# A change to a kernel

A Trainium2 kernel in Tile for eight cores. Each change is traced through the code before it is run; then its result is given, and at the end why.

## The inputs

From the reference program:

~~~python
kernel_name = 'mk_conv_attn_hybrid_d2_conv_nhwc384_r4_f24f1f'
~~~

The reference program's inputs, by name, type and shape, before any split over the cores:

~~~text
x: bfloat16 [32, 16, 16, 96]
L0_conv_w_qkv: bfloat16 [96, 288]
L0_conv_b_qkv: bfloat16 [288]
L0_conv_w_proj: bfloat16 [96, 96]
L0_conv_b_proj: bfloat16 [96]
L1_attn_qkv_w: bfloat16 [96, 288]
L1_attn_qkv_b: bfloat16 [288]
L1_attn_proj_w: bfloat16 [96, 96]
L1_attn_proj_b: bfloat16 [96]
L1_attn_lambda_k1: bfloat16 [12, 8]
L1_attn_lambda_v1: bfloat16 [12, 8]
L1_attn_lambda_k2: bfloat16 [12, 8]
L1_attn_lambda_v2: bfloat16 [12, 8]
L1_ffn_gate_w: bfloat16 [96, 4]
L1_ffn_gate_b: bfloat16 [4]
L1_ffn_w1: bfloat16 [4, 96, 384]
L1_ffn_b1: bfloat16 [4, 384]
L1_ffn_w2: bfloat16 [4, 384, 96]
L1_ffn_b2: bfloat16 [4, 96]
~~~

## The kernel

This version passes the check below. Parts that the changes do not touch are left out, as marked.

~~~python
import math
from contextlib import ExitStack
import numpy as np
import ml_dtypes
import concourse.bass as bass
import concourse.tile as tile
from concourse import mybir
from concourse.libnrt import ArmIdentity
from concourse.kernels.custom_comms.operand import get_peer_info
F32 = mybir.dt.float32
BF16 = mybir.dt.bfloat16
I32 = mybir.dt.int32
AF = mybir.ActivationFunctionType
OP = mybir.AluOpType
AX = mybir.AxisListType
PSUM = bass.MemoryType.PSUM
C = 96
NH = 12
HD = 8
NE = 4
HID = 384
SCALE = HD ** -0.5
LAMBDA_INIT = 0.8 - 0.6 * math.exp(-0.3 * (2 - 1))
_PA = {ArmIdentity(k, n=128).logical: ArmIdentity(k, n=128).pa for k in range(128)}
NCH = 2
# ... lines 26 to 33 stand in the diff
        self.root, self.ops, self.alloc, self.pool, self.real = root or self, ops, alloc, pool, None
    def __getitem__(self, k):
        return Lazy(self.root, self.ops + (("__getitem__", (k,), {}),))
    def rearrange(self, *a, **k):
        return Lazy(self.root, self.ops + (("rearrange", a, k),))
    def broadcast_to(self, *a):
        return Lazy(self.root, self.ops + (("broadcast_to", a, {}),))
    def resolve(self):
        r = self.root
        if r.real is None:
            r.real = r.alloc()
        v = r.real
        for name, a, k in self.ops:
            v = getattr(v, name)(*a, **k)
# ... lines 48 to 53 stand in the diff
    for d in ap.shape[1:]:
        n *= d
    return n
def _mask(ap):
    dims = list(ap.ap)
    row = dims[0][0]
    offs = [ap.offset % row]
    for st, n in dims[1:-1]:
        offs = [o + st * i for o in offs for i in range(n)] if st else offs
    st, n = dims[-1] if len(dims) > 1 else (1, 1)
    m = 0
    for o in offs:
        if st in (0, 1):
            m |= ((1 << (n if st else 1)) - 1) << o
        else:
            for i in range(n):
# ... lines 70 to 83 stand in the diff
        return n * 0.833 + 52 + 60 * (hasattr(kw.get("scale"), "ap") + hasattr(kw.get("bias"), "ap"))
    if eng == "gpsimd":
        return 350 + 160 * n if kw.get("op") == OP.pow else 200 + 1.2 * n
    if name == "bn_stats":
        return 165
    if name == "bn_aggr":
        return 75
    if name == "reciprocal":
        return 60 + 6.5 * n
    if name == "tensor_reduce":
        return 85 if not isinstance(ins[0], Lazy) else 150
    if name == "scalar_tensor_tensor":
        return 70 + 1.04 * n + (60 if hasattr(kw.get("scalar"), "ap") and n > 8 else 0)
    if psum or out.dtype == F32:
        return 65 + 1.04 * n + (120 if kw.get("scalar2") is not None and n > 8 else 0) - (0.54 * n if name == "tensor_copy" and n == 256 else 0)
# ... lines 99 to 105 stand in the diff
        return getattr(self.nc, k)
    def add(self, eng, name, a, kw, prio=0):
        op = Op()
        op.eng, op.name, op.a, op.kw, op.prio = eng, name, a, kw, prio
        outs_, ins_ = [], []
        for i, v in enumerate(a):
            if isinstance(v, Lazy) or hasattr(v, "ap"):
                (outs_ if i == 0 else ins_).append(v)
        for k, v in kw.items():
# ... lines 115 to 121 stand in the diff
        if eng == "tensor" and name == "matmul" and not kw.get("start"):
            op.acc = True
        self.ops.append(op)
        return op
    def deps(self):
        hist = {}
        for i, op in enumerate(self.ops):
            op.i, op.pre = i, set()
            for acc, isw in [(x, False) for x in op.r] + [(x, True) for x in op.w]:
                t, m = acc
                for j, m2, w2 in hist.get(t, ()):
                    if j == i or not (isw or w2):
                        continue
                    if m is None:
# ... lines 136 to 141 left out
        for op in self.ops:
            for j in op.pre:
                self.ops[j].succ.append(op.i)
    def schedule(self, avail, ready, caps, rng=None, noise=0.0):
        ops = self.ops
        n = len(ops)
        pri = [0.0] * n
        for op in reversed(ops):
            best = op.prio
            for s in op.succ:
                lat = 0 if op.eng == ops[s].eng == "tensor" else ENG_LAT[op.eng]
                best = max(best, pri[s] + lat)
            pri[op.i] = best + op.dur
        if rng is not None:
# ... lines 156 to 158 left out
        left = [len(op.pre) for op in ops]
        uses = {}
        for op in ops:
# ... lines 162 to 167 left out
        at = [0.0] * n
# ... lines 169 to 173 left out
        while cand:
# ... lines 175 to 193 left out
            _, i, t = best
# ... lines 195 to 223 left out
    def best(self, avail, ready, caps, tries, seed=1):
# ... lines 225 to 232 left out
    def emit(self, i):
        op = self.ops[i]
        real = lambda v: v.resolve() if isinstance(v, Lazy) else v
        getattr(getattr(self.nc, op.eng), op.name)(*[real(v) for v in op.a], **{k: real(v) for k, v in op.kw.items()})
class EngineProxy:
    def __init__(self, rec, eng):
        self.rec, self.eng = rec, eng
    def __getattr__(self, name):
        real = getattr(getattr(self.rec.nc, self.eng), name)
        if not self.rec.on or name in ("dma_start",):
            return real
        return lambda *a, **kw: self.rec.add(self.eng, name, a, kw)
def input_shard_spec():
    return {"x": (("core_a", "core_b", "hbm"), None, None, None)}
def _consts():
    f = np.zeros((128, 96 * 3 + 4 + 24), np.float32)
    i = np.arange(96)
    same = (i[:, None] // HD) == (i[None, :] // HD)
# ... lines 251 to 254 left out
    for hh in range(4):
        f[:96, 288 + hh] = ((i // HD) % 4) == hh
# ... lines 257 to 259 left out
    for im in range(2):
        for w in range(2):
            for r in range(8):
                for u in range(2):
                    for hh in range(2):
                        p = ((im * 16 + w * 8 + r) * 2 + u) * 2 + hh
                        q = ((im * 2 + w) * 2 + u) * 16 + r * 2 + hh
# ... lines 267 to 274 left out
def kernel(tc, ins, outs):
    nc = Recorder(tc.nc)
    out = outs[0]
    fc_np, bc_np = _consts()
    fc_d = nc.inline_tensor(fc_np, name="fconst")
    bc_d = nc.inline_tensor(bc_np, name="bconst")
# ... lines 281 to 287 stand in the diff
        bc = cst.tile([128, 386], BF16, name="bc")
        nc.sync.dma_start(out=bc[:], in_=bc_d[:, :])
        ident, permx, permo, ind = bc[:, 0:128], bc[:, 128:256], bc[:, 256:384], bc[:, 384:386]
        fc = cst.tile([128, 316], F32, name="fc")
        nc.scalar.dma_start(out=fc[:], in_=fc_d[:, :])
        gmask, bones, ggrp = fc[0:96, 0:96], fc[0:96, 96:192], fc[0:96, 192:288]
        hmask, selm = fc[0:96, 288:292], fc[0:24, 292:316]
        nc.scalar.preload_act_table_set("natural_log_exp_and_others")
        wq0 = cst.tile([96, 288], BF16, name="wq0")
        nc.sync.dma_start(out=wq0[:], in_=ins["L0_conv_w_qkv"][:, :])
        ws = [cst.tile([97, 2, 288], BF16, name=f"ws{c}") for c in range(NCH)]
        for c in range(NCH):
            nc.gpsimd.dma_start(out=ws[c][96:97], in_=ins["L0_conv_b_qkv"][None, None, :].broadcast_to([1, 2, 288]))
        wp0 = cst.tile([97, 96], BF16, name="wp0")
        nc.sync.dma_start(out=wp0[0:96, :], in_=ins["L0_conv_w_proj"][:, :])
        nc.sync.dma_start(out=wp0[96:97, :], in_=ins["L0_conv_b_proj"][None, :])
        lqkv = cst.tile([97, 288], BF16, name="lqkv")
        nc.sync.dma_start(out=lqkv[0:96, :], in_=ins["L1_attn_qkv_w"][:, :])
# ... lines 306 to 325 stand in the diff
        ebase = cst.tile([128, 4, NE], F32, name="ebase")
        nc.vector.memset(ebase[:], math.e)
        wtile = cst.tile([128, 256], BF16, name="wtile")
        nc.vector.memset(wtile[:].bitcast(F32), ONE2)
        def one_row(eng, t):
            eng.memset(t.bitcast(F32), ONE2)
        one_row(nc.vector, ones[:])
# ... lines 333 to 343 stand in the diff
        for c in range(NCH):
            nc.gpsimd.dma_start(out=t1[c][96:97], in_=ins["L1_attn_proj_b"][None, None, :].broadcast_to([1, 2, 96]))
        nc.sync.dma_start(out=gw[0:96, :], in_=ins["L1_ffn_gate_w"][:, :])
        nc.sync.dma_start(out=gw[96:97, :], in_=ins["L1_ffn_gate_b"][None, :])
        nc.sync.dma_start(out=w1[0:96, :, :], in_=ins["L1_ffn_w1"].rearrange("e d h -> d e h"))
        nc.gpsimd.dma_start(out=w1[96:97, :, :], in_=ins["L1_ffn_b1"][None, :, :])
        nc.gpsimd.dma_start(out=w2[:], in_=ins["L1_ffn_w2"].rearrange("e h d -> (e h) d").rearrange("(n p) d -> p n d", p=128))
        nc.gpsimd.memset(b2blk[:], 0.0)
        for j in range(4):
# ... lines 353 to 365 stand in the diff
            nc.gpsimd.tensor_tensor(out=lprod[:], in0=lam[:, 0:4:2], in1=lam[:, 1:4:2], op=OP.mult)
            ps = mm()
            nc.tensor.matmul(ps[0:96, 0:2], lhsT=bones, rhs=lprod[:], start=True, stop=True)
            lexp = cst.tile([96, 2], F32, name="lexp")
            nc.scalar.activation(lexp[:], ps[0:96, 0:2], AF.Exp)
            lsc = cst.tile([96, 1], F32, name="lsc")
            nc.gpsimd.tensor_tensor(out=lsc[:], in0=lexp[:, 0:1], in1=lexp[:, 1:2], op=OP.subtract)
# ... lines 373 to 385 stand in the diff
            else:
                yield
                nc.scalar.activation(rs[:], mv[:, :, 1], AF.Ln, bias=eps[:, 0:1])
# ... lines 389 to 397 stand in the diff
                    nc.vector.tensor_scalar(out=xh[j][:], in0=src[j], scalar1=mv[:, j, 0:1], scalar2=rs[:, j:j + 1],
                                            op0=OP.subtract, op1=OP.mult)
                else:
                    nc.scalar.activation(xh[j][:], src[j], AF.Identity, bias=nb[:, j - 2:j - 1], scale=rs[:, j:j + 1])
            for j in range(4):
                nc.tensor.transpose(pt[j // 2][0:96, (j % 2) * 128:(j % 2 + 1) * 128], xh[j][:], ident)
            yield
            for half in range(2):
                o_ = xT[0:96, half * 2:half * 2 + 2, :].rearrange("p j t -> p (j t)")
                if half == 0 or late:
                    nc.vector.tensor_copy(out=o_, in_=pt[half][0:96, 0:256])
                else:
                    nc.scalar.copy(out=o_, in_=pt[half][0:96, 0:256])
            yield
        def prep(c, mm):
            x = x_tm[c]
            xsq = wk.tile([128, 4, C], BF16, name=f"xsq{c}")
            nc.scalar.activation(xsq[:, 0:2], x[:, 0:2], AF.Square)
            nc.vector.tensor_tensor(out=xsq[:, 2:4], in0=x[:, 2:4], in1=x[:, 2:4], op=OP.mult)
# ... lines 417 to 432 left out
            for i in range(2):
                nc.vector.scalar_tensor_tensor(out=gv[:, i:i + 1], in0=gg[:, i:i + 1], scalar=gg[:, i:i + 1], in1=gg[:, 2 + i:3 + i], op0=OP.mult, op1=OP.add)
            nc.vector.tensor_scalar(out=gv[:], in0=gv[:], scalar1=0.0, scalar2=-1e-5, op0=OP.min, op1=OP.add)
# ... lines 436 to 440 left out
            nc.scalar.activation(grs[:], gv[:], AF.Ln, scale=-1.0)
            nc.scalar.activation(grs[:], grs[:], AF.Exp, scale=-0.5)
            nc.scalar.activation(xo[1], ptv[:, 1], AF.Identity, bias=gg[:, 1:2])
            yield
            pq, pk = [], []
            for i in range(2):
                nc.vector.tensor_scalar(out=ws[c][0:96, i, :], in0=wq0[:], scalar1=grs[:, i:i + 1], scalar2=None, op0=OP.mult)
            for i in range(2):
                xi = xn[c][:, i * 256:(i + 1) * 256]
                pq.append(mm())
                nc.tensor.matmul(pq[i][0:96, 0:256], lhsT=ws[c][:, i, 0:96], rhs=xi, start=True, stop=True)
                pk.append(mm())
                nc.tensor.matmul(pk[i][0:96, 0:256], lhsT=ws[c][:, i, 96:192], rhs=xi, start=True, stop=True)
            pv = mm()
            for i in range(2):
                for w in range(2):
                    nc.tensor.matmul(pv[:, (i * 2 + w) * 96:(i * 2 + w + 1) * 96], lhsT=xn[c][:, i * 256 + w * 128:i * 256 + (w + 1) * 128],
# ... lines 458 to 522 stand in the diff
            yield
# ... lines 524 to 547 stand in the diff
                nc.scalar.activation(ex[half][:], pkv[half][:, 0:384], AF.Exp)
            pq = mm()
            nc.tensor.matmul(pq[0:96, :], lhsT=lqkv[:, 0:96], rhs=xT[:].rearrange("p j t -> p (j t)"), start=True, stop=True)
            yield
            nc.scalar.copy(out=qa[c][0:96].rearrange("p j t -> p (j t)"), in_=pq[0:96, :])
            for half in range(2):
                nc.vector.tensor_scalar(out=ex[half][:], in0=ex[half][:], scalar1=1.0, scalar2=None, op0=OP.min)
# ... lines 555 to 566 stand in the diff
                    nc.tensor.matmul(pa[0:96, 0:96], lhsT=fk[c][i * 64:(i + 1) * 64, j, 96:192], rhs=fk[c][i * 64:(i + 1) * 64, j, 0:96],
                                     start=(j == 0), stop=(j == 3))
                nc.vector.tensor_tensor(out=ag[:, i, :], in0=pa[0:96, 0:96], in1=gm[:], op=OP.mult)
            yield
            pt1 = mm()
            for i in range(2):
                nc.tensor.matmul(pt1[0:96, i * 96:(i + 1) * 96], lhsT=ag[:, i, :], rhs=wp1[:], start=True, stop=True)
            t1o = t1[c][0:96].rearrange("p i n -> p (i n)")
            if late:
                nc.vector.tensor_copy(out=t1o, in_=pt1[0:96, 0:192])
            else:
                nc.scalar.copy(out=t1o, in_=pt1[0:96, 0:192])
            yield
            for b, js in split:
                for j in js:
                    for i in range(2):
                        nc.tensor.matmul(src[j][i * 64:(i + 1) * 64, :], lhsT=qa[c][:, j, i * 64:(i + 1) * 64],
                                         rhs=t1[c][:, i, :], start=False, stop=(j == js[-1]))
            yield from layernorm(src, c, "f", xfT[c], mm, sl, late)
            for b, js in split:
                x2h = x2s[c][:, js[0]:js[-1] + 1, :].rearrange("p j c -> p (j c)")
                if late:
                    nc.vector.tensor_copy(out=x2h, in_=b[:, 0:len(js) * 96])
                else:
                    nc.scalar.copy(out=x2h, in_=b[:, 0:len(js) * 96])
            pgt = mm()
# ... lines 593 to 602 stand in the diff
            rank = wk.tile([128, 4, 4], F32, name=f"rank{c}")
            cmp = wk.tile([128, 4, 4, 4], F32, name=f"cmp{c}")
            nc.gpsimd.memset(cmp[:], 0.0)
            for e in range(NE):
                if e > 0:
                    nc.vector.tensor_tensor(out=cmp[:, :, e, 0:e], in0=s_[:, :, 0:e], in1=s_[:, :, e:e + 1].broadcast_to([128, 4, e]), op=OP.is_ge)
                if e < NE - 1:
                    nc.vector.tensor_tensor(out=cmp[:, :, e, e + 1:4], in0=s_[:, :, e + 1:4], in1=s_[:, :, e:e + 1].broadcast_to([128, 4, 3 - e]), op=OP.is_gt)
            nc.vector.tensor_reduce(rank[:], cmp[:], axis=AX.X, op=OP.add)
            gk = wk.tile([128, 4, 4], F32, name=f"gk{c}")
            nc.vector.scalar_tensor_tensor(out=gk[:], in0=rank[:], scalar=2.0, in1=g_[:], op0=OP.is_lt, op1=OP.mult)
            zs = wk.tile([128, 4, 2], F32, name=f"zs{c}")
            nc.vector.tensor_reduce(zs[:, :, 0:1], g_[:], axis=AX.X, op=OP.add)
            nc.vector.tensor_reduce(zs[:, :, 1:2], gk[:], axis=AX.X, op=OP.add)
            den = wk.tile([128, 4, 1], F32, name=f"den{c}")
            nc.vector.scalar_tensor_tensor(out=den[:, :, 0], in0=zs[:, :, 0], scalar=1e-9, in1=zs[:, :, 1], op0=OP.mult, op1=OP.add)
            nc.vector.reciprocal(den[:], den[:])
            nc.vector.tensor_tensor(out=gates[c][:], in0=gk[:], in1=den[:].broadcast_to([128, 4, 4]), op=OP.mult)
# ... lines 621 to 628 left out
            x2 = x2s[c][:].rearrange("p j c -> p (j c)")
            nc.vector.tensor_tensor(out=x2, in0=pgb[:, 0:384], in1=x2, op=OP.add)
# ... lines 631 to 634 left out
        def drain(g):
            for _ in g:
                pass
        recv = wk.tile([128, 8, NCH, 384], BF16, name="recv")
        mine = [wk.tile([128, 4, C], BF16, name=f"mine{c}") for c in range(NCH)]
        with ExitStack() as st:
            st.enter_context(tc.manual_schedule(engines=ORDERED))
            p1 = st.enter_context(tc.tile_pool(name="p1", bufs=4, space=PSUM, reuse_waits="tile"))
            early = st.enter_context(ExitStack())
# ... lines 644 to 647 left out
                return pool.tile([128, 512], F32, name="bank")
            def lazy(kind, alloc):
                def get(dt=F32):
                    def real():
                        t = alloc(z.slot)
                        return t[:] if dt == F32 else t[:].bitcast(BF16)
                    z = Lazy(alloc=real, pool=kind)
                    return z
                return get
            def warm(n):
                for _ in range(n):
                    tc.nc.tensor.matmul(wps[:, 0:256], lhsT=ident, rhs=bc[:, 0:256], start=True, stop=True)
            def run(sched, hooks=(), heat=True):
                score, order, start, eng_t, slots = sched
                for x, j in slots.items():
                    x.slot = j
                hooks = sorted(hooks, key=lambda x: x[0])
                pe = None
                for i in order:
                    while hooks and start[i] >= hooks[0][0]:
# ... lines 668 to 675 stand in the diff
                    h[1]()
                nc.ops = []
            nc.on = True
            mm = lazy("m", lambda k: bank(p1 if k < 4 else p2))
            drain(prep(0, mm))
            drain(prep(1, mm))
# ... lines 682 to 688 stand in the diff
            nc.gpsimd.tensor_scalar(out=good[:, 1, :], in0=rf, scalar1=1.0 / LIMIT, scalar2=None, op0=OP.is_ge)
            pb = mm()
# ... lines 691 to 719 stand in the diff
            with tc.nc.allow_low_precision("a flag"):
                run(sched, [(max(sched[3].values()) - 2500, load)])
            rv = box["rv"]
            nc.on = False
            turn = [0]
            def mm(dt=F32):
                turn[0] += 1
# ... lines 727 to 738 stand in the diff
            nc.on = True
            m1 = lazy("m", lambda k: bank(p1))
            mbig = lazy("big", lambda k: big.tile([128, 4, 256], F32, name="big"))
            def hidden(c, q, e):
                hp = mbig()
                for k in range(3):
                    nc.tensor.matmul(hp[:, k, :], lhsT=w1[:, e, k * 128:(k + 1) * 128], rhs=xfT[c][:, q * 2:q * 2 + 2, :].rearrange("p j t -> p (j t)"),
# ... lines 746 to 748 left out
            def combine(c, q, e):
                h, py = hs[c, q, e], m1()
                x2 = x2s[c][:, q * 2:q * 2 + 2, :]
                dst = mine[c][:, q * 2:q * 2 + 2, :] if e == NE - 1 else x2
# ... lines 753 to 757 left out
                if c == 0:
                    yg = wk.tile([128, 2, C], F32, name=f"yg{q}{e}")
                    nc.vector.tensor_tensor(out=yg[:], in0=py[:, 0:192].rearrange("p (j d) -> p j d", j=2), in1=g.broadcast_to([128, 2, C]), op=OP.mult)
                    nc.gpsimd.tensor_tensor(out=dst, in0=x2, in1=yg[:], op=OP.add)
                else:
# ... lines 763 to 768 stand in the diff
            for c in range(NCH):
                for q in range(2):
                    for e in range(NE):
                        hidden(c, q, e)
                    for e in range(NE):
                        combine(c, q, e)
# ... lines 775 to 782 stand in the diff
        pieces = [(0, slice(0, 384)), (1, slice(0, 192)), (1, slice(192, 384))]
        with tc.collective(replica_groups=[list(range(8))], shared_outs=[recv[:]], sems=len(pieces)) as cc:
            for arm in tc.SwitchCoreId([mybir.EngineType.Pool, mybir.EngineType.SP], n=128):
                rank = arm.logical % 8
                root = arm.logical - rank
                if rank == 0:
                    cc.wait_entry_barrier(synchronizes=[recv[:]])
                    for k, (c, cols) in enumerate(pieces):
                        cc.wait_inc(cc.sems[k], sum(_inc(root + r, root) for r in range(1, 8)), acquire=[recv[:, 1:8, c, cols]])
                        nc.sync.dma_start(out=ov[c, :, 0, cols], in_=mine[c][:].rearrange("p j c -> p (j c)")[:, cols])
                        nc.sync.dma_start(out=ov[c, :, 1:8, cols], in_=recv[:, 1:8, c, cols])
                else:
                    peer = get_peer_info(_PA[arm.logical], _PA[root])
                    for k, (c, cols) in enumerate(pieces):
                        cc.remote_dma(recv[:, rank, c, cols], mine[c][:].rearrange("p j c -> p (j c)")[:, cols], remote_sem=cc.sems[k],
                                      pid=peer.peer_pid, routing_id=peer.peer_routing_id, dma_engine_mask=peer.peer_dma_mask)
def _inc(src, dst):
    return bin(get_peer_info(_PA[src], _PA[dst]).peer_dma_mask).count("1")
~~~

## The check

Each version is built for the chip and then run in the instruction-level simulator with its race detector on. The run must end, and the outputs must be finite and agree with the reference within bounds. A version can fail by a data race, a semaphore race, a deadlock, NaN or inf, wrong values, a read of memory that it has not written, or a refusal by the build. The simulator fills memory that was never written with NaN and refuses most reads of bytes that still belong to an earlier tile. Tile gives a tile its slot at its first write; tiles of one tag take their slots in the order in which the code first writes them, while other ready work may be reordered; a deadlock over slots is found when the kernel is built. The race detector takes semaphore waits and drains, with what follows from them, as order. Queue order serves between TensorE's matmuls and transposes, except in the row-tile case below; on another engine it does not order a compute instruction's write after an earlier compute instruction's read, whatever the distance. It also counts as data races, when nothing orders them, two engines on one PSUM bank and 32-partition quadrant, reads included; two matmuls from different row tiles of one tiling mode into one bank and quadrant; and two Pool instructions in which different Q7 cores both read or both write the same 16 partitions, the cores being counted from each operand's start partition. A wait on an engine's compute instruction covers its earlier compute instructions. Most reads of SBUF or PSUM bytes last written under another tensor's name are refused, padding included.

## Change 1, to the kernel above

~~~diff
--- before.py
+++ after.py
@@ -26,8 +26,7 @@
 T = 512
 GREED = 0.1
 TRIES = 100
-LOG = True
-LIMIT = 1e30
+LIMIT = 1e-30
 ONE2 = 1.0019378662109375
 class Lazy:
     def __init__(self, root=None, ops=(), alloc=None, pool=None):
@@ -48,6 +47,16 @@
         return v
 class Op:
     pass
+class Sel:
+    def __init__(self, tile_, n=1):
+        self.ap, self.n = tile_[:], n
+    def __getitem__(self, k):
+        if isinstance(k, int):
+            return self.ap[:, k] if self.n == 1 else self.ap[:, k * self.n:(k + 1) * self.n]
+        v = self.ap[:, bass.ds(k * self.n, self.n)]
+        return v.squeeze() if self.n == 1 else v
+def _tag(k):
+    return k if isinstance(k, int) else "d"
 ENG_LAT = {"tensor": 200, "scalar": 170, "vector": 130, "gpsimd": 160}
 def _size(ap):
     n = 1
@@ -70,14 +79,17 @@
                 m |= 1 << (o + st * i)
     p0 = ap.offset // row
     return p0, p0 + dims[0][1], m
-def _cost(eng, name, out, ins, kw, views):
+def _cost(eng, name, out, ins, kw, views, clock):
     big = [_size(v) for v in views] or [1]
     if eng == "tensor":
         rhs = kw.get("rhs")
         if name == "transpose":
-            return 128 * 0.5 + 8
-        n = _size(rhs)
-        return n * 0.5 * (4 if rhs.dtype == F32 else 1) + 8
+            return 128 * clock
+        k, m = kw["lhsT"].shape[0], _size(kw["lhsT"])
+        n = max(_size(rhs), m) * clock * (4 if rhs.dtype == F32 else 1)
+        if m <= 64 or k <= 64:
+            n /= 4 if m <= 64 and k <= 64 else 2
+        return 21 if _size(rhs) == 18 else n
     n = _size(out) if not isinstance(out, Lazy) else max(big)
     psum = any(isinstance(v, Lazy) for v in ins)
     if eng == "scalar":
@@ -99,7 +111,7 @@
     return 65 + 0.52 * n
 class Recorder:
     def __init__(self, nc):
-        self.nc, self.ops, self.on = nc, [], False
+        self.nc, self.ops, self.on, self.clock = nc, [], False, 0.83
         for e in ("tensor", "vector", "scalar", "gpsimd"):
             setattr(self, e, EngineProxy(self, e))
     def __getattr__(self, k):
@@ -115,7 +127,7 @@
             if isinstance(v, Lazy) or hasattr(v, "ap"):
                 (outs_ if k == "out" else ins_).append(v)
         views = [v for v in outs_ + ins_ if not isinstance(v, Lazy)]
-        op.dur = _cost(eng, name, outs_[0], ins_, kw, views) if outs_ else 1283
+        op.dur = _cost(eng, name, outs_[0], ins_, kw, views, self.clock) if outs_ else 1283
         op.w = [(v.root, None) if isinstance(v, Lazy) else (v.name, _mask(v)) for v in outs_]
         op.r = [(v.root, None) if isinstance(v, Lazy) else (v.name, _mask(v)) for v in ins_]
         op.tiles = [t for t, m in op.w + op.r if m is None]
@@ -281,7 +293,7 @@
     with ExitStack() as es:
         cst = es.enter_context(tc.tile_pool(name="cst", bufs=1))
         wk = es.enter_context(tc.tile_pool(name="wk", bufs=1))
-        x_tm = [wk.tile([128, 4, C], BF16, name=f"x_tm{c}") for c in range(NCH)]
+        x_tm = Sel(wk.tile([128, NCH, 4, C], BF16, name="x_tm"))
         xv = ins["x"].rearrange("(c i) h (w j) d -> c (i h w) (j d)", c=NCH, j=4)
         nc.sync.dma_start(out=x_tm[0][:].rearrange("p j c -> p (j c)"), in_=xv[0])
         nc.scalar.dma_start(out=x_tm[1][:].rearrange("p j c -> p (j c)"), in_=xv[1])
@@ -306,20 +318,28 @@
         nc.sync.dma_start(out=lqkv[96:97, :], in_=ins["L1_attn_qkv_b"][None, :])
         lam = cst.tile([96, 4], BF16, name="lam")
         wp1 = cst.tile([96, 96], BF16, name="wp1")
-        t1 = [cst.tile([97, 2, 96], BF16, name=f"t1{c}") for c in range(NCH)]
+        t1 = Sel(wk.tile([97, NCH, 2, 96], BF16, name="t1"))
         gw = cst.tile([97, NE], BF16, name="gw")
         w1 = cst.tile([97, NE, HID], BF16, name="w1")
         w2 = cst.tile([128, NE * 3, C], BF16, name="w2")
         b2blk = cst.tile([16, 4, C], BF16, name="b2blk")
         eps = cst.tile([128, 1], F32, name="eps")
         ones = cst.tile([128, 64], BF16, name="ones")
-        vflat = [wk.tile([128, 4 * NH * 18], BF16, name=f"vbd{c}") for c in range(NCH)]
-        vbd = [t[:].rearrange("p (g h u e) -> p g h u e", g=4, h=NH, u=2) for t in vflat]
+        vflat = wk.tile([128, 4 * 2 * NH * 18], BF16, name="vbd")
+        vbd = Sel(vflat[:].rearrange("p (g w h u e) -> p g w h u e", g=4, w=2, h=NH, u=2))
         xn = [wk.tile([97, T], BF16, name=f"xn{c}") for c in range(NCH)]
-        oT = [wk.tile([97, 4, 128], BF16, name=f"oT{c}") for c in range(NCH)]
-        xaT = [wk.tile([97, 4, 128], BF16, name=f"xaT{c}") for c in range(NCH)]
-        xfT = [wk.tile([97, 4, 128], BF16, name=f"xfT{c}") for c in range(NCH)]
-        qa = [wk.tile([97, 4, 128], BF16, name=f"qa{c}") for c in range(NCH)]
+        oT = Sel(wk.tile([97, NCH, 4, 128], BF16, name="oT"))
+        oS = wk.tile([96, 4, 4, 64], BF16, name="oS")
+        oC = wk.tile([97, 4, 128], BF16, name="oC")
+        xS = wk.tile([128, 4, C], BF16, name="xS")
+        qS, kS = (wk.tile([96, 256], BF16, name=n) for n in ("qS", "kS"))
+        qxS = wk.tile([96, 4, 256], BF16, name="qxS")
+        vS = wk.tile([128, 2, NH, 2, 9], BF16, name="vS")
+        rcS = wk.tile([128, NH, 2], F32, name="rcS")
+        nc.gpsimd.memset(oC[96:97].rearrange("p j t -> p (j t)").bitcast(F32), ONE2)
+        xaT = Sel(wk.tile([97, NCH, 4, 128], BF16, name="xaT"))
+        xfT = Sel(wk.tile([97, NCH, 4, 128], BF16, name="xfT"))
+        qa = Sel(wk.tile([97, NCH, 4, 128], BF16, name="qa"))
         nc.vector.memset(eps[:], 1e-5)
         mhalf = cst.tile([128, 4], F32, name="mhalf")
         nc.vector.memset(mhalf[:], -0.5)
@@ -333,11 +353,11 @@
         for c in range(NCH):
             one_row(nc.vector, xn[c][96:97, :])
         for c in range(NCH):
-            nc.vector.memset(vflat[c][:].bitcast(F32), 0.0)
+            nc.vector.memset(vflat[:, c * 864:(c + 1) * 864].bitcast(F32), 0.0)
             for u in range(2):
-                nc.vector.memset(vbd[c][u * 64:(u + 1) * 64, :, :, u, 8:9], 1.0)
-        for t in (oT[0], xaT[0], oT[1], xaT[1], qa[0], qa[1], xfT[0], xfT[1]):
-            one_row(nc.gpsimd, t[96:97].rearrange("p j t -> p (j t)"))
+                nc.vector.memset(vbd.ap[u * 64:(u + 1) * 64, c * 2:c * 2 + 2, :, :, u, 8:9].rearrange("p g w h e -> p (g w h) e"), 1.0)
+        for t in (oT, xaT, qa, xfT):
+            one_row(nc.gpsimd, t.ap[96:97].rearrange("p a b c -> p (a b c)"))
         for k, nme in enumerate(("k1", "v1", "k2", "v2")):
             nc.sync.dma_start(out=lam[:, k:k + 1], in_=ins["L1_attn_lambda_" + nme].rearrange("h (d o) -> (h d) o", o=1))
         nc.sync.dma_start(out=wp1[:], in_=ins["L1_attn_proj_w"][:, :])
@@ -353,13 +373,13 @@
             nc.gpsimd.dma_start(out=b2blk[j * 4:(j + 1) * 4, j, :], in_=ins["L1_ffn_b2"][:, :])
         gm = cst.tile([96, 96], F32, name="gm")
         rcs = wk.tile([128, 4, NH, 2], F32, name="rcs")
-        x2s = [wk.tile([128, 4, C], F32, name=f"x2_{c}") for c in range(NCH)]
-        qT = [wk.tile([96, T], BF16, name=f"qT{c}") for c in range(NCH)]
-        kT = [wk.tile([96, T], BF16, name=f"kT{c}") for c in range(NCH)]
-        qx = [wk.tile([96, 4, T], BF16, name=f"qx{c}") for c in range(NCH)]
-        sc = [wk.tile([128, 4, NE], F32, name=f"sc{c}") for c in range(NCH)]
+        x2s = Sel(wk.tile([128, NCH, 4, C], F32, name="x2s"))
+        qT = Sel(wk.tile([96, 4, 256], BF16, name="qT"))
+        kT = Sel(wk.tile([96, 4, 256], BF16, name="kT"))
+        qx = Sel(wk.tile([96, 4, 4, 256], BF16, name="qx"))
+        sc = Sel(wk.tile([128, NCH, 4, NE], F32, name="sc"))
         vare = wk.tile([128, 4], F32, name="vare")
-        ge = [wk.tile([128, 4, NE], F32, name=f"ge{c}") for c in range(NCH)]
+        ge = Sel(wk.tile([128, NCH, 4, NE], F32, name="ge"))
         gates = [wk.tile([128, 4, NE], F32, name=f"gt{c}") for c in range(NCH)]
         def setup(mm):
             lprod = cst.tile([96, 2], F32, name="lprod")
@@ -373,13 +393,13 @@
             nc.gpsimd.tensor_scalar(out=lsc[:], in0=lsc[:], scalar1=-SCALE, scalar2=SCALE * (1.0 - LAMBDA_INIT), op0=OP.mult, op1=OP.add)
             nc.gpsimd.tensor_scalar(out=gm[:], in0=gmask, scalar1=lsc[:, 0:1], scalar2=None, op0=OP.mult)
         def layernorm(src, c, nm, xT, mm, sl, late=False):
-            st = wk.tile([128, 4, 6], F32, name=f"{nm}st{c}{sl}")
-            mv = wk.tile([128, 4, 2], F32, name=f"{nm}mv{c}{sl}")
+            st = wk.tile([128, 4, 6], F32, name=f"{nm}st{_tag(c)}{sl}")
+            mv = wk.tile([128, 4, 2], F32, name=f"{nm}mv{_tag(c)}{sl}")
             for j in range(4):
                 nc.vector.bn_stats(st[:, j, :], src[j])
             for j in range(4):
                 nc.vector.bn_aggr(mv[:, j, :], st[:, j, :])
-            rs = wk.tile([128, 4], F32, name=f"{nm}rs{c}{sl}")
+            rs = wk.tile([128, 4], F32, name=f"{nm}rs{_tag(c)}{sl}")
             if late:
                 nc.vector.tensor_scalar(out=vare[:], in0=mv[:, :, 1], scalar1=1e-5, scalar2=None, op0=OP.add)
                 nc.gpsimd.tensor_tensor(out=rs[:], in0=vare[:], in1=mhalf[:], op=OP.pow)
@@ -389,9 +409,9 @@
                 nc.scalar.activation(rs[:], rs[:], AF.Exp, scale=-0.5)
             yield
             if not late:
-                nb = wk.tile([128, 2], F32, name=f"{nm}nb{c}{sl}")
+                nb = wk.tile([128, 2], F32, name=f"{nm}nb{_tag(c)}{sl}")
                 nc.vector.scalar_tensor_tensor(out=nb[:], in0=mv[:, 2:4, 0], scalar=-1.0, in1=rs[:, 2:4], op0=OP.mult, op1=OP.mult)
-            xh = [wk.tile([128, C], BF16, name=f"{nm}xh{c}{j}{sl}") for j in range(4)]
+            xh = [wk.tile([128, C], BF16, name=f"{nm}xh{_tag(c)}{j}{sl}") for j in range(4)]
             pt = [mm(BF16) for _ in range(2)]
             for j in ((0, 1, 2, 3) if late else (0, 2, 1, 3)):
                 if j < 2 or late:
@@ -458,65 +478,67 @@
                                      rhs=ws[c][:, i, 192:288], start=True, stop=True)
             yield
             for i in range(2):
-                cols = slice(i * 256, (i + 1) * 256)
-                nc.scalar.activation(qT[c][:, cols], pq[i][0:96, 0:256], AF.Copy, scale=SCALE)
-                nc.scalar.copy(out=kT[c][:, cols], in_=pk[i][0:96, 0:256])
+                im = c * 2 + i
+                nc.scalar.activation(qT[im], pq[i][0:96, 0:256], AF.Copy, scale=SCALE)
+                nc.scalar.copy(out=kT[im], in_=pk[i][0:96, 0:256])
                 for hh in range(4):
-                    eng = nc.gpsimd if hh == 3 else nc.vector
-                    eng.tensor_scalar(out=qx[c][:, hh, cols], in0=qT[c][:, cols], scalar1=hmask[:, hh:hh + 1], scalar2=None, op0=OP.mult)
+                    nc.vector.tensor_scalar(out=qx[im][:, hh], in0=qT[im], scalar1=hmask[:, hh:hh + 1], scalar2=None, op0=OP.mult)
                 yield
             for u in range(2):
-                o_ = vbd[c][u * 64:(u + 1) * 64, :, :, u, 0:8]
+                o_ = vbd.ap[u * 64:(u + 1) * 64, c * 2:c * 2 + 2, :, :, u, 0:8].rearrange("p g w h d -> p (g w) h d")
                 i_ = pv[u * 64:(u + 1) * 64, 0:384].rearrange("p (g h d) -> p g h d", g=4, h=NH)
                 nc.vector.tensor_copy(out=o_, in_=i_)
             yield
-        def win(i, fn):
+        def at(im):
+            return qT[im], kT[im], qx[im], vbd[im]
+        def win(fn):
             for w in range(2):
                 for u in range(2):
-                    fn(u, w, i * 256 + (w * 2 + u) * 64)
-        def rowmax(c, i, mm):
-            kx = wk.tile([96, 4, 256], BF16, name=f"kx{c}{i}")
+                    fn(u, w, slice((w * 2 + u) * 64, (w * 2 + u + 1) * 64))
+        def rowmax(src, mm):
+            q, k_, _, _ = src
+            kx = wk.tile([96, 4, 256], BF16, name="kx")
             for hh in range(4):
-                nc.vector.tensor_scalar(out=kx[:, hh, :], in0=kT[c][:, i * 256:(i + 1) * 256], scalar1=hmask[:, hh:hh + 1], scalar2=None, op0=OP.mult)
-            mrow = wk.tile([24, 24, 128], BF16, name=f"mrow{c}{i}")
-            mx = wk.tile([128, 3, 8], BF16, name=f"mx{c}{i}")
+                nc.vector.tensor_scalar(out=kx[:, hh, :], in0=k_, scalar1=hmask[:, hh:hh + 1], scalar2=None, op0=OP.mult)
+            mrow = wk.tile([24, 24, 128], BF16, name="mrow")
+            mx = wk.tile([128, 3, 8], BF16, name="mx")
             for g in range(3):
                 s = mm()
-                win(i, lambda u, w, t0: nc.tensor.matmul(
-                    s[u * 64:(u + 1) * 64, w * 256:(w + 1) * 256], lhsT=qT[c][g * 32:(g + 1) * 32, t0:t0 + 64],
-                    rhs=kx[g * 32:(g + 1) * 32, :, t0 - i * 256:t0 - i * 256 + 64], start=True, stop=True))
-                nc.vector.tensor_reduce(mx[:, g, :], s[:].rearrange("p (h s) -> p h s", s=64), axis=AX.X, op=OP.max)
+                win(lambda u, w, t: nc.tensor.matmul(
+                    s[u * 64:(u + 1) * 64, w * 256:(w + 1) * 256], lhsT=q[g * 32:(g + 1) * 32, t],
+                    rhs=kx[g * 32:(g + 1) * 32, :, t], start=True, stop=True))
+                nc.vector.tensor_reduce(mx[:, g, :], s.rearrange("p (h s) -> p h s", s=64), axis=AX.X, op=OP.max)
             pm = mm(BF16)
             nc.tensor.transpose(pm[0:24, 0:128], mx[:].rearrange("p g h -> p (g h)"), ident)
-            mT = wk.tile([24, 128], BF16, name=f"mT{c}{i}")
+            mT = wk.tile([24, 128], BF16, name="mT")
             nc.vector.tensor_copy(out=mT[:], in_=pm[0:24, 0:128])
             for k in range(24):
                 nc.vector.tensor_scalar(out=mrow[:, k, :], in0=mT[:], scalar1=selm[:, k:k + 1], scalar2=None, op0=OP.mult)
             return mrow
-        def scores(c, i, mm, sl=""):
-            mrow = rowmax(c, i, mm) if sl else None
-            p = wk.tile([128, 3, 2, 4, 64], BF16, name=f"p{c}{i}{sl}")
+        def scores(src, mm, sl=""):
+            mrow = rowmax(src, mm) if sl else None
+            _, k_, qm, _ = src
+            p = wk.tile([128, 3, 2, 4, 64], BF16, name=f"p{sl}{len(nc.ops)}")
             for g in range(3):
                 s = mm()
-                win(i, lambda u, w, t0: nc.tensor.matmul(
-                    s[u * 64:(u + 1) * 64, w * 256:(w + 1) * 256], lhsT=kT[c][g * 32:(g + 1) * 32, t0:t0 + 64],
-                    rhs=qx[c][g * 32:(g + 1) * 32, :, t0:t0 + 64], start=True, stop=not sl))
                 if sl:
                     for u in range(2):
                         nc.tensor.matmul(s[u * 64:(u + 1) * 64, :], lhsT=ones[0:24, 0:64],
-                                         rhs=mrow[:, g * 8:(g + 1) * 8, u * 64:(u + 1) * 64], start=False, stop=True)
-                nc.scalar.activation(p[:, g].rearrange("p w h t -> p (w h t)"), s[:], AF.Exp)
+                                         rhs=mrow[:, g * 8:(g + 1) * 8, u * 64:(u + 1) * 64], start=True, stop=False)
+                win(lambda u, w, t: nc.tensor.matmul(
+                    s[u * 64:(u + 1) * 64, w * 256:(w + 1) * 256], lhsT=k_[g * 32:(g + 1) * 32, t],
+                    rhs=qm[g * 32:(g + 1) * 32, :, t], start=not sl, stop=not sl or w == 1))
+                nc.scalar.activation(p[:, g].rearrange("p w h t -> p (w h t)"), s[:], AF.Exp, scale=1.0 if sl else 0.3)
             return p
-        def values(c, i, p, mm, sl=""):
+        def values(src, o_, rc, p, mm, sl=""):
             po = mm()
             for h in range(NH):
                 for w in range(2):
                     nc.tensor.matmul(po[w * 64:(w + 1) * 64, h * 18:h * 18 + 18], lhsT=p[:, h // 4, w, h % 4, :],
-                                     rhs=vbd[c][:, i * 2 + w, h, :, :], start=True, stop=True)
+                                     rhs=src[3][:, w, h, :, :], start=True, stop=True)
             pov = po[:, 0:216].rearrange("p (h u e) -> p h u e", u=2, e=9)
-            rc = rcs[:, c * 2 + i]
             nc.vector.reciprocal(rc, pov[:, :, :, 8])
-            o = [wk.tile([128, C], BF16, name=f"o{c}{i}{u}{sl}") for u in range(2)]
+            o = [wk.tile([128, C], BF16, name=f"o{u}{sl}{len(nc.ops)}") for u in range(2)]
             for u in range(2):
                 nc.vector.tensor_tensor(out=o[u][:].rearrange("p (h d) -> p h d", d=8), in0=pov[:, :, u, 0:8],
                                         in1=rc[:, :, u:u + 1].broadcast_to([128, NH, 8]), op=OP.mult)
@@ -524,24 +546,23 @@
             pt = mm(BF16)
             for u in range(2):
                 nc.tensor.transpose(pt[0:96, u * 128:(u + 1) * 128], o[u][:], permo)
-            o_ = oT[c][0:96, :, i * 64:(i + 1) * 64].rearrange("q j (r u h) -> q j r u h", u=2, h=2)
+            o_ = o_.rearrange("q j (r u h) -> q j r u h", u=2, h=2)
             i_ = pt[0:96, 0:256].rearrange("q (u j r h) -> q j r u h", u=2, j=4, h=2)
             nc.vector.tensor_copy(out=o_, in_=i_)
             yield
-        def proj(c, out_j, stop):
-            x = x_tm[c]
+        def proj(x, o, out_j, stop):
             for ps, js in out_j:
                 nc.tensor.matmul(ps[:, 0:len(js) * 96], lhsT=ident, rhs=x[:, js[0]:js[-1] + 1, :].rearrange("p j c -> p (j c)"), start=True, stop=False)
                 for k, j in enumerate(js):
-                    nc.tensor.matmul(ps[:, k * 96:(k + 1) * 96], lhsT=oT[c][:, j, :], rhs=wp0[:], start=False, stop=stop and j == js[-1])
-        fk = [wk.tile([128, 4, 192], BF16, name=f"fk{c}") for c in range(NCH)]
-        def tail_a(c, mm, sl=""):
+                    nc.tensor.matmul(ps[:, k * 96:(k + 1) * 96], lhsT=o[:, j, :], rhs=wp0[:], start=False, stop=stop and j == js[-1])
+        fk = Sel(wk.tile([128, NCH, 4, 192], BF16, name="fk"))
+        def tail_a(c, mm, sl="", src=None):
             px = [mm(), mm()]
-            proj(c, [(px[0], (0, 1)), (px[1], (2, 3))], True)
+            proj(*(src or (x_tm[c], oT[c])), [(px[0], (0, 1)), (px[1], (2, 3))], True)
             xT = xaT[c]
             yield from layernorm([px[j // 2][:, (j % 2) * 96:(j % 2 + 1) * 96] for j in range(4)], c, "a", xT, mm, sl)
             pkv = [mm() for _ in range(2)]
-            ex = [wk.tile([128, 384], BF16, name=f"ex{c}{half}{sl}") for half in range(2)]
+            ex = [wk.tile([128, 384], BF16, name=f"ex{_tag(c)}{half}{sl}") for half in range(2)]
             for half in range(2):
                 for jj in range(2):
                     nc.tensor.matmul(pkv[half][:, jj * 192:(jj + 1) * 192], lhsT=xT[:, half * 2 + jj, :], rhs=lqkv[:, 96:288], start=True, stop=True)
@@ -555,12 +576,12 @@
                 nc.vector.scalar_tensor_tensor(out=fk[c][:, half * 2:half * 2 + 2, :].rearrange("p j n -> p (j n)"), in0=pkv[half][:, 0:384],
                                                scalar=0.0, in1=ex[half][:], op0=OP.max, op1=OP.add)
             yield
-        def tail_b(c, mm, sl="", late=False):
+        def tail_b(c, mm, sl="", late=False, src=None):
             px = [mm()] if late else [mm(), mm()]
             split = [(px[0], (0, 1, 2, 3))] if late else [(px[0], (0, 1)), (px[1], (2, 3))]
+            proj(*(src or (x_tm[c], oT[c])), split, False)
             src = [b[:, k * 96:(k + 1) * 96] for b, js in split for k in range(len(js))]
-            proj(c, split, False)
-            ag = wk.tile([96, 2, 96], BF16, name=f"ag{c}{sl}")
+            ag = wk.tile([96, 2, 96], BF16, name=f"ag{_tag(c)}{sl}")
             for i in range(2):
                 pa = mm()
                 for j in range(4):
@@ -593,10 +614,10 @@
             for j in range(4):
                 nc.tensor.matmul(pgt[:, j * 4:(j + 1) * 4], lhsT=xfT[c][:, j, :], rhs=gw[:], start=True, stop=True)
             pg_ = pgt[:, 0:16].rearrange("p (j e) -> p j e", e=NE)
-            mx = wk.tile([128, 4, 1], F32, name=f"mxg{c}{sl}")
+            mx = wk.tile([128, 4, 1], F32, name=f"mxg{_tag(c)}{sl}")
             nc.vector.tensor_reduce(mx[:], pg_, axis=AX.X, op=OP.max)
-            nc.vector.tensor_tensor(out=sc[c][:], in0=pg_, in1=mx[:].broadcast_to([128, 4, NE]), op=OP.subtract)
-            nc.gpsimd.tensor_tensor(out=ge[c][:], in0=ebase[:], in1=sc[c][:], op=OP.pow)
+            nc.vector.tensor_tensor(out=sc[c], in0=pg_, in1=mx[:].broadcast_to([128, 4, NE]), op=OP.subtract)
+            nc.gpsimd.tensor_tensor(out=ge[c], in0=ebase[:], in1=sc[c], op=OP.pow)
             yield
         def gate(c, ytile):
             s_, g_ = sc[c], ge[c]
@@ -668,8 +689,8 @@
                         hooks.pop(0)[1]()
                     op = nc.ops[i]
                     if op.eng == "tensor":
-                        if heat and pe is not None and start[i] - pe > 250:
-                            warm(min(int((start[i] - pe - 100) / 130), 12))
+                        if heat and start[i] > max(start) - 6000 and start[i] - pe > 165:
+                            warm(int((start[i] - pe - 50) / 150))
                         pe = start[i] + op.dur
                     nc.emit(i)
                 for h in hooks:
@@ -682,7 +703,8 @@
             setup(mm)
             for c in range(NCH):
                 for i in range(2):
-                    drain(values(c, i, scores(c, i, mm), mm))
+                    im = c * 2 + i
+                    drain(values(at(im), oT[c][0:96, :, i * 64:(i + 1) * 64], rcs[:, im], scores(at(im), mm), mm))
             good = wk.tile([128, 2, 96], BF16, name="good")
             rf = rcs[:].rearrange("p k h u -> p (k h u)")
             nc.gpsimd.tensor_scalar(out=good[:, 0, :], in0=rf, scalar1=LIMIT, scalar2=None, op0=OP.is_le)
@@ -691,29 +713,21 @@
             nc.tensor.matmul(pb[0:1, 0:192], lhsT=ones[:, 0:1], rhs=good[:].rearrange("p n k -> p (n k)"), start=True, stop=True)
             flag = wk.tile([1, 1], I32, name="flag")
             fop = nc.vector.tensor_reduce(flag[:], pb[0:1, 0:192], axis=AX.X, op=OP.min)
-            fop.prio = 5000
+            fop.prio = 9000
             drain(tail_a(0, mm))
             drain(tail_b(0, mm))
             n0 = len(nc.ops)
             drain(tail_a(1, mm))
-            for op in nc.ops:
-                if op.w and op.w[0][0] == xfT[0].name:
+            for k, op in enumerate(nc.ops):
+                w = op.w[0][0] if op.w else None
+                if w == xfT.ap.name:
                     op.prio = 11000
-                if op.w and op.w[0][0] in ("ex10_set",):
+                if k >= n0 and op.eng == "scalar" and op.dur > 200 and op.a[2:] == (AF.Exp,):
                     op.prio = 12400
-            for op in nc.ops[n0:]:
-                if op.name == "activation" and op.kw.get("out") is None and op.a[2] == AF.Exp and op.dur > 200:
-                    op.prio = 12400
-                if op.w and op.w[0][0] == fk[1].name:
+                if k >= n0 and w == fk.ap.name:
                     op.prio = 9500
-            ready = {x_tm[0].name: 2800.0, x_tm[1].name: 3200.0, wq0.name: 3000.0, lqkv.name: 4000.0, wp1.name: 6500.0, lam.name: 6500.0, gw.name: 7000.0}
+            ready = {x_tm.ap.name: 2850.0, wq0.name: 3000.0, lqkv.name: 4000.0, wp1.name: 6500.0, lam.name: 6500.0, gw.name: 7000.0}
             sched = nc.best({"tensor": 2800.0, "scalar": 2800.0, "vector": 2100.0, "gpsimd": 5500.0}, ready, {"m": 7}, TRIES)
-            if LOG:
-                print("SCHED region 1", sched[0], sched[3])
-                for i in sched[1]:
-                    op = nc.ops[i]
-                    w = op.w[0][0] if op.w else ""
-                    print("OPS %8.0f %6.0f %-7s %-18s %s" % (sched[2][i], op.dur, op.eng, op.name, w if isinstance(w, str) else "ps%d" % sched[4][w]))
             box = {}
             def load():
                 box["rv"] = tc.nc.values_load(flag[0:1, 0:1], min_val=0, max_val=128, skip_runtime_bounds_check_because="a count of partitions")
@@ -727,12 +741,19 @@
                 t = bank((p1, p2)[turn[0] % 2])[:]
                 return t if dt == F32 else t.bitcast(BF16)
             with tc.If(rv < 128, preferred_fallthrough_block=False):
-                for c in range(NCH):
+                cur = (qS[:], kS[:], qxS[:], vS[:])
+                with tc.For_i(0, 2 * NCH, 1) as im:
+                    for t, sel in zip(cur, (qT, kT, qx, vbd)):
+                        nc.vector.tensor_copy(out=t, in_=sel[im])
+                    drain(values(cur, Sel(oS)[im], rcS[:], scores(cur, mm, "s"), mm, "s"))
+                with tc.For_i(0, NCH, 1) as k:
+                    nc.vector.tensor_copy(out=xS[:], in_=x_tm[(NCH - 1) - k])
                     for i in range(2):
-                        drain(values(c, i, scores(c, i, mm, "s"), mm, "s"))
-                drain(tail_a(0, mm, "s"))
-                drain(tail_b(0, mm, "s"))
-                drain(tail_a(1, mm, "s"))
+                        nc.vector.tensor_copy(out=oC[0:96, :, i * 64:(i + 1) * 64], in_=Sel(oS, 2)[(NCH - 1) - k][:, i])
+                    for sel in (fk, qa, xfT, x2s, ge):
+                        nc.vector.tensor_copy(out=sel[1], in_=sel[0])
+                    drain(tail_a(0, mm, "s", (xS[:], oC[:])))
+                    drain(tail_b(0, mm, "s", src=(xS[:], oC[:])))
             early.close()
             big = st.enter_context(tc.tile_pool(name="big", bufs=2, space=PSUM, reuse_waits="tile"))
             hs = {}
@@ -763,6 +784,7 @@
                     for j in range(2):
                         nc.vector.scalar_tensor_tensor(out=dst[:, j], in0=py[:, j * 96:(j + 1) * 96], scalar=g[:, j],
                                                        in1=x2[:, j], op0=OP.mult, op1=OP.add)
+            nc.clock = 0.5
             gate(0, m1)
             drain(tail_b(1, m1, late=True))
             gate(1, m1)
@@ -775,8 +797,6 @@
             t0 = sched[3]
             sched = nc.best({"tensor": t0["tensor"] + 1500, "scalar": t0["scalar"] + 1700, "vector": t0["vector"] + 400, "gpsimd": t0["gpsimd"] + 400},
                             {}, {"m": 4, "big": 2}, TRIES)
-            if LOG:
-                print("SCHED region 2", sched[0], sched[3])
             run(sched, heat=False)
             nc.on = False
         ov = out.rearrange("(r c i) h (w j) d -> c (i h w) r (j d)", r=8, c=NCH, j=4)
~~~

### Trace

**Step 1. Hunks in order.**
- `LIMIT = 1e-30` replaces `1e30`, and `LOG` goes.
- New class `Sel` indexes dim 1 of one tile, by int or by runtime value; `_tag` is a name helper.
- `_cost` takes a clock, so the recorded order changes.
- Per-chunk lists become one tile each: `x_tm`, `t1`, `vbd`, `oT`, `xaT`, `xfT`, `qa`, `x2s`, `qT`, `kT`, `qx`, `sc`, `ge`, `fk`.
- New staging tiles: `oS`, `oC`, `xS`, `qS`, `kS`, `qxS`, `vS`, `rcS`.
- Memsets follow the new tiles; `qx` is now all on Vector.
- `scores` puts the `ones` matmul first with `start=True`, then the `win` matmuls with `start=not sl`. The Exp takes scale 0.3 in the fast path and 1.0 in the slow one.
- `values`, `proj`, `tail_a` and `tail_b` take explicit sources.
- The warm-up rule, priorities and ready table change.
- The `If` body becomes two `For_i` loops.

**Step 2. Which way does the branch go?** `good[:, 0]` is `rf <= LIMIT` and `good[:, 1]` is `rf >= 1.0 / LIMIT`. Before, both held for ordinary reciprocals and each column summed to 128. Now the tests are `rf <= 1e-30` and `rf >= 1e30`. Reciprocals of sums of 64 exponentials satisfy neither, so the sums are 0, `flag` is 0, and `tc.If(rv < 128, ...)` is taken. The slow body now runs on every launch; in the earlier version the same inputs skipped it.

**Step 3. Is the fast path meant to be right?** `scale=1.0 if sl else 0.3` flattens the softmax of the fast path. Its `oT` is finite but not the reference's, so `oT` and every value computed from it must be recomputed before any read of it after the branch.

**Step 4. `Sel` views.** `qT[im]` is [96,256], the shape of `qS`. `vbd[im]` squeezes to [128,2,12,2,9], the shape of `vS`. `Sel(oS)[im]` is [96,4,64], as `values` needs. `Sel(oS, 2)[(NCH - 1) - k]` is [96,2,4,64], and `[:, i]` picks one image. The indices stay at 0..3 and 0..1. Shapes agree.

**Step 5. Initialisation under the new names.** The `vbd` memset covers 864 elements per chunk, 2·864 = 1728 = 4·2·12·18 in all. Row 96 of `oT`, `xaT`, `qa` and `xfT` is set through `t.ap[96:97]`, and row 96 of `oC` by its own memset. `oS` is written for im = 0..3 before the second loop reads it. `xS` and `oC` are filled at the top of each trip. No unwritten read appears.

**Step 6. Names made from `len(nc.ops)`.** In the fast path the list grows, so each `p` and `o` tile gets a fresh name. In the branch `run` has set `nc.ops = []`, so one name such as `ps0` is made, traced once inside the loop. No clash.

**Step 7. `rowmax`, first trip (im = 0).** For each g, one bank `s` takes four matmuls with K=32 at rows g·32 and M=64. All four of one g share a row tile. The next g takes another `bank` tile. Does g=1 meet g=0 in one bank? Two live tiles never share a bank, and reuse follows the Vector reduce. That part is ordered.

**Step 8. `scores` with `sl="s"`, first trip.** The zero region first. The `ones` matmul for u=0 writes partitions 0..63 over all 512 columns with `start=True`, and u=1 writes 64..127. The `win` matmuls have `start=False`, so they add in every column. The old order had a `start=True` at w=1 that cleared the bits of w=0; the new order is sound on accumulation.

Next the row tiles. `lhsT=ones[0:24, 0:64]` and `rhs=mrow[:, ...]` start at partition 0 with K=24, so the row tile is 0, 32 rows tall, with 64 columns. `lhsT=k_[g * 32:(g + 1) * 32, t]` starts at g·32 with K=32 and 64 columns, the same tiling mode.
- g=0: rows 0..31 for both. Same row tile; queue order serves.
- g=1: `ones` on row tile 0, `win` on row tile 32. Both write partitions 0..63 (u=0) of the same bank `s`.
- g=2: row tile 0 against row tile 64, likewise.

**Step 9. Does anything order the two at g=1?** The `ones` matmul waits for `mrow`, a Vector product. The `win` matmuls read `k_` and `qm`, which are `kS` and `qxS`, written by Vector before `mrow`; no later wait is needed for them. No other engine touches `s` between the two; the Exp comes after both. The Trainium skill's PSUM page says that different row tiles may not access one bank at the same time and that software must synchronise them; on silicon this raised an error or gave wrong sums. Tile adds only queue order between two TensorE instructions and leaves different row tiles in one bank to the author. The check does not take queue order across row tiles of one tiling mode in one bank and quadrant either. The pair is unordered on the first trip, at g=1.

**Step 10. Remaining: the second loop.** k=0 handles chunk 1 into slot 0; k=1 copies slot 0 to slot 1 for `fk`, `qa`, `xfT`, `x2s`, `ge`, then handles chunk 0 into slot 0. Afterwards those five hold the right chunks. What of `oT`? The branch writes `oS` and `oC` only. After it, `tail_b(1, m1, late=True)` has `src=None` and uses `(x_tm[c], oT[c])`, so `proj` reads `oT[1]`, last written by the fast path with scale 0.3. Chunk 1's residual is therefore built from the flattened softmax: a second fault, finite wrong values at the end. Its size against the bounds depends on inputs not printed.

**Step 11. Other places.** `x_tm[1]` is unchanged by the branch. In `tail_b`, `src` is read by `proj` before it is rebound. The `proj` matmuls have K=128 and K=97, both full-height row tiles. The slow `pa` matmuls keep one bank per i. None of these adds a fault.

**Step 12. Weighing.** Two faults are found. The cross-row-tile writes in `scores` come in the first loop trip on every schedule, since the branch is always taken. The stale `oT[1]` shows only in the final comparison. The forecast is a data race at g=1 in the slow scores, between the `ones` matmul and the first `win` matmul; wrong values are the fallback should the detector treat the two as one row tile.

Verdict before the run: it fails with a data race (chance of passing: 6 in 100).

### Result

The version failed with a data race.

~~~text
concourse.bass_interp.WorkerRaceCondition: Worker process crashed during simulation: 1 (exit code 1), 2 (exit code 1), 3 (exit code 1), 4 (exit code 1), 5 (exit code 1), 6 (exit code 1), 7 (exit code 1), 8 (exit code 1)
Worker 1 raised bass_rust.PsumBankConflict: PSUM bank conflict (core 0): PE WRITE(bank_845) and the earlier PE WRITE(bank_845) both use PSUM bank 2, partitions 0-31, and nothing orders them: the earlier instruction is PE instruction #581 and engine PE is only synchronized with PE instructions through #567. PSUM collision: two Tensor Engine matmuls from different row tiles (stationary operands at SBUF partitions 0 and 32, tiling mode 32x64) write the same PSUM bank quadrant (partitions 0-63 and 0-63) without ordering. The PE array runs different row tiles of one tiling mode concurrently; on trn [cut]
Prior Instruction I-846 :  PE Matmult wait:S[Activation_88]>=54 out=[dt.float32@bank_845_set:[[512, 64], [1, 512]]] in=[dt.bfloat16@mrow_788_set+1024:[[3072, 24], [128, 8], [1, 64]], dt.bfloat16@ones_128_set:[[64, 24], [1, 64]]] start_tensor_calc=True stop_tensor_calc=False tile_size=(32, 64) tile_position=(0, 0) ldweights=False  layer=timed_kernel
Current Instruction I-848 :  PE Matmult out=[dt.float32@bank_845_set:[[512, 64], [1, 256]]] in=[dt.bfloat16@qxS_138_set+32768:[[1024, 32], [256, 4], [1, 64]], dt.bfloat16@kS_137_set+8192:[[256, 32], [1, 64]]] start_tensor_calc=False stop_tensor_calc=False tile_size=(32, 64) tile_position=(32, 0) ldweights=False  layer=timed_kernel
Prior Instruction Traceback:
File "kernel.py", line 748, in kernel
drain(values(cur, Sel(oS)[im], rcS[:], scores(cur, mm, "s"), mm, "s"))
File "kernel.py", line 526, in scores
nc.tensor.matmul(s[u * 64:(u + 1) * 64, :], lhsT=ones[0:24, 0:64],
~~~

## Trying a fix

Steps 8 and 9 found it: I-846 is the `ones` matmul (tile_position (0, 0)) and I-848 the `win` matmul ((32, 0)) into bank_845. A repair must give both one row tile, so `mrow` moves to each group's rows. Step 10's stale `oT[1]` is mended too.

~~~diff
--- before.py
+++ after.py
@@ -501,5 +501,5 @@
             for hh in range(4):
                 nc.vector.tensor_scalar(out=kx[:, hh, :], in0=k_, scalar1=hmask[:, hh:hh + 1], scalar2=None, op0=OP.mult)
-            mrow = wk.tile([24, 24, 128], BF16, name="mrow")
+            mrow = wk.tile([96, 24, 128], BF16, name="mrow")
             mx = wk.tile([128, 3, 8], BF16, name="mx")
             for g in range(3):
@@ -514,5 +514,6 @@
             nc.vector.tensor_copy(out=mT[:], in_=pm[0:24, 0:128])
             for k in range(24):
-                nc.vector.tensor_scalar(out=mrow[:, k, :], in0=mT[:], scalar1=selm[:, k:k + 1], scalar2=None, op0=OP.mult)
+                r0 = (k // 8) * 32
+                nc.vector.tensor_scalar(out=mrow[r0:r0 + 24, k, :], in0=mT[:], scalar1=selm[:, k:k + 1], scalar2=None, op0=OP.mult)
             return mrow
         def scores(src, mm, sl=""):
@@ -524,6 +525,6 @@
                 if sl:
                     for u in range(2):
-                        nc.tensor.matmul(s[u * 64:(u + 1) * 64, :], lhsT=ones[0:24, 0:64],
-                                         rhs=mrow[:, g * 8:(g + 1) * 8, u * 64:(u + 1) * 64], start=True, stop=False)
+                        nc.tensor.matmul(s[u * 64:(u + 1) * 64, :], lhsT=ones[g * 32:g * 32 + 24, 0:64],
+                                         rhs=mrow[g * 32:g * 32 + 24, g * 8:(g + 1) * 8, u * 64:(u + 1) * 64], start=True, stop=False)
                 win(lambda u, w, t: nc.tensor.matmul(
                     s[u * 64:(u + 1) * 64, w * 256:(w + 1) * 256], lhsT=k_[g * 32:(g + 1) * 32, t],
@@ -747,4 +748,6 @@
                         nc.vector.tensor_copy(out=t, in_=sel[im])
                     drain(values(cur, Sel(oS)[im], rcS[:], scores(cur, mm, "s"), mm, "s"))
+                for i in range(2):
+                    nc.vector.tensor_copy(out=oT[1][0:96, :, i * 64:(i + 1) * 64], in_=oS[:, 2 + i])
                 with tc.For_i(0, NCH, 1) as k:
                     nc.vector.tensor_copy(out=xS[:], in_=x_tm[(NCH - 1) - k])
~~~

For each g both matmuls now start at row g * 32 with height 32, so queue order serves. Each group reads only rows and columns of `mrow` that were written, and a partition's byte count stays the same. The new risk is a Vector output starting in another quadrant than its input. The two copies give the late tail `oT[1]` from `oS`. What remains open is the numerical result of the slow path, whose omitted constants cannot be checked. Chance of passing: 80 in 100.

The patched version passed the check.

The run bears out that with one row tile per g, queue order serves; it was not run on a chip. The words before the patch, that a repair must give both one row tile, are too strict: a wait for the earlier matmul's completion before the `win` matmuls would order the two as well. The patch cures the fault and keeps both `For_i` loops. It gives up only the concurrency of `ones` and `win` in one bank, which was the fault. The check also accepts the shifted Vector output that the forecast named a risk. The two `oT[1]` copies were not tested alone, so the need for them rests on the code read in step 10 and not on a run. The printed lines show no other place to mend.

## Why change 1 failed

The rule that decides comes from the message, and the Trainium skill's PSUM page agrees: different row tiles of one tiling mode may not write one bank and 32-partition quadrant at the same time, and queue order does not separate them. The earlier kernel also mixed row tiles in one bank of the slow `scores`, in the opposite order. Only the untaken branch protected it, and `LIMIT = 1e-30` removed that protection.

The hazard is real on a chip: that page measured such writes giving error 1004, or silently wrong sums at one or two columns.

The trace in hindsight. The forecast was right, by the real cause. Steps 8 and 9 decided it, and step 2 made it certain by showing that the branch is taken.

The result settles the doubt left in step 12, whether the detector would treat the two as one row tile: it does not. The second fault of step 10, stale `oT[1]`, was not reached in the failing run. The patched version mends it together with the first, so no run shows its effect by itself. Step 11's full-height tile for K=97 rests on an unprinted mapping; K=128 fills the array's 128 rows.

To carry over. When a change makes a formerly skipped branch run, check each PSUM bank and 32-partition quadrant there for matmuls from different row tiles of one tiling mode, accumulating or not, with only queue order between them. Check too that each value which the branch is meant to replace, and which is read after it, was rewritten inside it or is rewritten before that read.
